# A change to a kernel

A Trainium2 kernel in raw Bass for eight cores. Each change is traced through the code before it is run; then its result is given, and at the end why.

## The inputs

From the reference program:

~~~python
kernel_name = 'mk_decoder_postln_d2_seqx_r8_d0ede3'
~~~

The reference program's inputs, by name, type and shape, before any split over the cores:

~~~text
x: float32 [16, 64, 512]
ctx_4096: float32 [16, 64, 512]
L0_attn_weight_qkv: float32 [6144, 512]
L0_attn_weight_proj: float32 [512, 4096]
L0_xattn_Wq: float32 [512, 512]
L0_xattn_bq: float32 [512]
L0_xattn_Wk: float32 [512, 512]
L0_xattn_bk: float32 [512]
L0_xattn_Wv: float32 [512, 512]
L0_xattn_bv: float32 [512]
L0_xattn_interference: float32 [16, 4, 4]
L0_xattn_amp: float32 [1]
L0_xattn_Wo: float32 [512, 512]
L0_xattn_bo: float32 [512]
L0_ffn_W_base: float32 [512, 512]
L0_ffn_b_base: float32 [512]
L0_ffn_W_router: float32 [8, 512]
L0_ffn_b_router: float32 [8]
L0_ffn_lora_A: float32 [8, 512, 16]
L0_ffn_lora_B: float32 [8, 16, 512]
L1_attn_Wq: float32 [4096, 512]
L1_attn_Wk: float32 [1024, 512]
L1_attn_Wv: float32 [1024, 512]
L1_attn_Wo: float32 [512, 4096]
L1_xattn_Wq: float32 [512, 512]
L1_xattn_bq: float32 [512]
L1_xattn_Wk: float32 [512, 128]
L1_xattn_bk: float32 [128]
L1_xattn_Wv: float32 [512, 128]
L1_xattn_bv: float32 [128]
L1_xattn_Wo: float32 [512, 512]
L1_xattn_bo: float32 [512]
L1_ffn_router_w: float32 [512, 16]
L1_ffn_router_b: float32 [16]
L1_ffn_router_bias: float32 [16]
L1_ffn_ew1: float32 [16, 512, 128]
L1_ffn_eb1: float32 [16, 128]
L1_ffn_ew2: float32 [16, 512, 128]
L1_ffn_eb2: float32 [16, 128]
L1_ffn_ew3: float32 [16, 128, 512]
L1_ffn_eb3: float32 [16, 512]
L1_ffn_sw1: float32 [512, 256]
L1_ffn_sb1: float32 [256]
L1_ffn_sw2: float32 [512, 256]
L1_ffn_sb2: float32 [256]
L1_ffn_sw3: float32 [256, 512]
L1_ffn_sb3: float32 [512]
~~~

## The kernel

This version passes the check below. Parts that the changes do not touch are left out, as marked.

~~~python
from contextlib import ExitStack
import numpy as np
import concourse.bass as bass
from concourse import mybir
F32 = mybir.dt.float32
F32R = mybir.dt.float32r
ALU = mybir.AluOpType
ACT = mybir.ActivationFunctionType
AX = mybir.AxisListType
CORES = 8
P = 128
SEQ_A, SEQ_B, DM = 16, 64, 512
BATCHES = SEQ_A // CORES
KC = DM // P
GROUPS, QPG, HD = 8, 4, 128
HEADS = GROUPS * QPG
SB = SEQ_B
KEYS = SEQ_A * SEQ_B
PAIR_KEYS = 2 * SEQ_A
PAIRS = SEQ_B // 2
QUARTERS = 4
QUARTER_PAIRS = PAIRS // QUARTERS
JS = PAIRS // 4
EPS = 1e-5
MASKED = -1e30
BLOCK = 1024
# ... lines 27 to 30 left out
def wait(engine, semaphore, value):
    if value > 0:
        engine.wait_ge(semaphore, value)
def three_pass(pe, out, s_hi, s_lo, m_hi, m_lo, start, stop):
    pe.matmul(out, s_hi, m_hi, start=start, stop=False, skip_group_check=True)
    pe.matmul(out, s_hi, m_lo, start=False, stop=False, skip_group_check=True)
    return pe.matmul(out, s_lo, m_hi, start=False, stop=stop, skip_group_check=True)
# ... lines 38 to 41 left out
class WeightStream:
    def __init__(self, nc, ctx, flat):
        self.nc, self.flat = nc, flat
        self.raw = ctx.enter_context(nc.sbuf_tensor("w_raw", [P, RAW_SLOTS, BLOCK], F32))
        self.w_hi = ctx.enter_context(nc.sbuf_tensor("w_hi", [P, SPLIT_SLOTS, BLOCK], F32R))
        self.w_lo = ctx.enter_context(nc.sbuf_tensor("w_lo", [P, SPLIT_SLOTS, BLOCK], F32R))
# ... lines 48 to 52 left out
    def block(self, width, used_by, split=False):
        n = len(self.widths)
        self.widths.append(width)
        self.used_by.append(used_by)
        self.offset.append(self.offset[-1] + P * width)
        if split:
            self.split_at[n] = len(self.split)
            self.split.append(n)
        return n
# ... lines 62 to 72 left out
    def high(self, act, n):
# ... lines 74 to 77 left out
        self.nc.scalar.copy(self.w_hi[:, m % SPLIT_SLOTS, 0:w], self.raw[:, n % RAW_SLOTS, 0:w]).then_inc(self.hi_done, 1)
# ... lines 79 to 91 left out
    def columns(self, n, start, stop):
        return self.raw[:, n % RAW_SLOTS, start:stop]
class Core:
    def __init__(self, nc, ctx, d):
        self.nc, self.d = nc, d
        sb = lambda name, shape, dt=F32: ctx.enter_context(nc.sbuf_tensor(name, shape, dt))
        self.stream = WeightStream(nc, ctx, d["weights"])
# ... lines 99 to 102 left out
        self.bank = ctx.enter_context(nc.psum_tensor("banks", [P, 8, 512], F32))
        self.sem = lambda name: nc.alloc_semaphore(name=name)
        self.norm_semaphores = [self.sem("norm_" + name) for name in Norm.NAMES]
        self.cross_semaphores = [self.sem("cross_" + name) for name in CrossAttention.NAMES]
        self.still = sb("still", [P, P])
        self.still_set = self.sem("still_set")
        self.eps = sb("eps", [P, 1])
        self.eps_set = self.sem("eps_set")
        self.ident_loaded = self.sem("ident_loaded")
        self.ctx_loaded = self.sem("ctx_loaded")
    def project(self, pe, out, blocks, n, start=True, stop=True, source=None, chunks=range(KC)):
        x = self.xT if source is None else source
        per_block = KC // len(blocks)
        for k in chunks:
            if k % per_block == 0:
                self.stream.ready(pe, blocks[k // per_block])
            col = k % per_block * n
            mm = pe.matmul(out, x[:, k, :], self.stream.columns(blocks[k // per_block], col, col + n),
                           start=start and k == 0, stop=stop and k == KC - 1, skip_group_check=True)
        return mm
    def busy(self, pe, b, n):
        for _ in range(n):
            pe.matmul(self.bank[:, b, 0:P], self.still[:], self.still[:], start=True, stop=True, skip_group_check=True)
    def residual(self, pe, out, start):
        return pe.matmul(out, self.ident[:], self.x[:], start=start, stop=False, skip_group_check=True)
class Norm:
    CHAIN = 6
    HALF = DM // 2
    NAMES = ("step", "dev_done", "normed", "turned", "x_front_done", "x_back_done")
    def __init__(self, core, ctx, name, i, out_bank, turn_banks, out_done):
        self.core, self.nc, self.i = core, core.nc, i
        sb = lambda n, shape: ctx.enter_context(core.nc.sbuf_tensor(f"{name}_{n}", shape, F32))
# ... lines 135 to 140 left out
    def rows(self, dve):
# ... lines 142 to 157 left out
        for h in range(2):
            half = slice(h * self.HALF, (h + 1) * self.HALF)
            nc.vector.tensor_scalar(x[:, half], self.out[:, half], self.mv[:, 0:1], self.rstd[:, 0:1],
                                    ALU.subtract, ALU.mult).then_inc(self.normed, 1)
    def root(self, act, after=None):
# ... lines 163 to 168 left out
    def turn(self, pe):
        for h in range(2):
            pe.wait_ge(self.normed, 2 * self.i + h + 1)
            for k in range(KC // 2):
                col = h * self.HALF + k * P
                mm = pe.transpose(self.turn_banks[h][:, k * P:(k + 1) * P], self.core.x[:, col:col + P], self.core.ident[:])
            mm.then_inc(self.turned, 1)
    def front(self, act):
        act.wait_ge(self.turned, 2 * self.i + 1)
        self.nc.scalar.copy(self.halves(self.core.xT, 0), self.turn_banks[0]).then_inc(self.x_front_done, 1)
# ... lines 179 to 184 left out
class Constants:
    def __init__(self, core, ctx, name, widths, rows={}):
        self.d = {n: core.d[f"{name}_{n}"] for n in widths}
        self.rows = rows
        self.tensors = {n: ctx.enter_context(core.nc.sbuf_tensor(f"{name}_{n}", [rows.get(n, P), w], F32)) for n, w in widths.items()}
        self.semaphore = core.sem(f"{name}_small_loaded")
        self.loaded = (self.semaphore, 16 * len(widths))
    def load(self, sp):
        for n, to in self.tensors.items():
            src = self.d[n]
            if n not in self.rows and src.shape[0] == 1:
                src = src.broadcast_to([P, src.shape[1]])
            sp.dma_start(to[:], src).then_inc(self.semaphore, 16)
    def __getitem__(self, n):
        return self.tensors[n]
class ColumnAttention:
    def __init__(self, core, ctx):
        self.core, self.nc = core, core.nc
        sb = lambda name, shape, dt=F32, where=ctx: where.enter_context(core.nc.sbuf_tensor(f"l0a_{name}", shape, dt))
        sem = lambda name: core.sem(f"l0a_{name}")
        self.mask = sb("mask", [P, P])
        self.sT = sb("sT", [P, 2, 2, P])
# ... lines 207 to 213 stand in the diff
        self.xkT = sb("xkT", [P, KC, KEYS])
# ... lines 215 to 227 stand in the diff
            if g == 0:
                self.wq[g] = [block(DM, (self.q_done, 1)) for _ in range(KC)]
                continue
            first = block(BLOCK, (self.q_done, g + 1))
# ... lines 232 to 238 stand in the diff
                self.wv.append(block(BLOCK, (self.o_done, g + 2)))
            if g > 0:
                self.wo[g - 1] = [block(BLOCK, (self.out_done, 2 * g - 1 + h), split=True) for h in range(2)]
        self.wo[GROUPS - 1] = [block(BLOCK, (self.out_done, 2 * GROUPS - 1 + h), split=True) for h in range(2)]
        self.last = (self.out_done, 2 * GROUPS)
    def sync(self, sp):
        core, d = self.core, self.core.d
        sp.dma_start(core.xT[:].rearrange("p k n -> p (k n)"), d["xqT"]).then_inc(self.xq_loaded, 16)
        core.stream.load(sp, self.wq[5][1] + 1)
        for k in range(KC):
            sp.dma_start(self.xkT[:, k, :], d["xkT"][:, k * KEYS:(k + 1) * KEYS]).then_inc(self.keys_loaded, 16)
        sp.dma_start(core.ident[:], d["ident"]).then_inc(core.ident_loaded, 16)
        sp.dma_start(self.mask[:], d["mask0"]).then_inc(self.mask_loaded, 16)
        core.stream.load(sp, self.wq[GROUPS - 1][1] + 1)
        sp.dma_start(core.x[:], d["x_rows"]).then_inc(self.x_loaded, 16)
# ... lines 254 to 259 stand in the diff
            wait(pe, self.qT_lo_done, g - 1)
            per_block = KC // len(self.wq[g])
            for k in range(KC):
                n = self.wq[g][k // per_block]
                if k % per_block == 0:
                    stream.ready(pe, n)
                for h in range(QPG):
                    col = k % per_block * DM + h * HD
                    mm = pe.matmul(bank[:, g % 2, h * P:(h + 1) * P], stream.columns(n, col, col + HD), core.xT[:, k, :],
                                   start=k == 0 and h == 0, stop=k == KC - 1, skip_group_check=True)
            mm.then_inc(self.q_done, 1)
        def absorb(g):
            pe.wait_ge(self.qT_lo_done, g + 1)
            stream.ready(pe, self.wk[g // 2])
            for c in range(KC):
                wait(pe, (self.qk_even_done, self.qk_odd_done)[c % 2], 2 * (g - 1) + c // 2 + 1)
                col = g % 2 * DM + c * P
                w_hi, w_lo = stream.halves(self.wk[g // 2], col, col + P)
# ... lines 278 to 286 stand in the diff
                                   start=c == 0, stop=c == KC - 1, skip_group_check=True, tile_position=(0, i * PAIR_KEYS))
            if j == 1:
                mm.then_inc(self.scores_done, 1)
        def turn_scores(q):
            if q == 0:
                pe.wait_ge(core.ident_loaded, 16)
            pe.wait_ge(self.masked, q + 1)
            wait(pe, self.shifted, q - 1)
            for j in range(2):
                mm = pe.transpose(bank[:, 2 + q % 2, j * P:(j + 1) * P], self.sT[:, q % 2, j, :], core.ident[:])
            mm.then_inc(self.scores_turned, 1)
        def turn_probs(q):
            pe.wait_ge(self.prob_ready, q + 1)
            for j in range(2):
                mm = pe.transpose(bank[:, self.prob_bank(q), j * P:(j + 1) * P],
# ... lines 302 to 329 stand in the diff
                               start=n == 0, stop=n == KC - 1, skip_group_check=True)
            mm.then_inc(self.o_done, 1)
        def output(g):
            pe.wait_ge(self.o_lo_done, g + 1)
            for h in range(QPG):
                if h % 2 == 0:
# ... lines 336 to 351 left out
        pe.wait_ge(self.qk_odd_done, 2 * GROUPS)
        scores(0, 0)
        scores(0, 1)
        for q in range(1, QUARTERS):
            scores(q, 0)
            turn_scores(q - 1)
# ... lines 358 to 384 stand in the diff
    def absorbed_keys(self, g, c):
        to = self.qk[:, c, :, QPG * g:QPG * (g + 1)]
        return to, self.core.bank[:, 4 + c, :].rearrange("p (h t) -> p t h", h=QPG)
    def next_outputs(self, g):
        blocks = [n for pair in self.wo.values() for n in pair]
        return blocks[2:3] if g == 0 else blocks[2 * g + 1:2 * g + 3]
    def scalar(self, act):
        nc, bank, stream = self.nc, self.core.bank, self.core.stream
        def read_absorbed(g):
            for c in (1, 3):
                act.wait_ge(self.absorbed, KC * g + c + 1)
                nc.scalar.copy(*self.absorbed_keys(g, c)).then_inc(self.qk_odd_done, 1)
        for g in range(GROUPS):
            act.wait_ge(self.q_done, g + 1)
            wait(act, self.absorbed, KC * (g - 1))
            nc.scalar.copy(self.qT_hi[:, g % 2], bank[:, g % 2, :]).then_inc(self.qT_hi_done, 1)
            if g % 2 == 0:
                stream.high(act, self.wk[g // 2])
            if g > 0:
                read_absorbed(g - 1)
        read_absorbed(GROUPS - 1)
        def exponent(q):
            act.wait_ge(self.shifted, q + 1)
# ... lines 408 to 429 stand in the diff
        for g in range(GROUPS):
            act.wait_ge(self.o_done, g + 1)
            wait(act, self.out_done, 2 * (g - 1))
            nc.scalar.copy(*self.by_row(self.oT_hi, g)).then_inc(self.o_hi_done, 1)
            for n in self.next_outputs(g):
                stream.high(act, n)
    def vector_queries(self, dve):
        nc, bank, stream = self.nc, self.core.bank, self.core.stream
# ... lines 438 to 451 left out
    def vector_softmax(self, dve):
        nc, bank = self.nc, self.core.bank
        def mask_scores(q):
            dve.wait_ge(self.scores_done, q + 1)
            wait(dve, self.scores_turned, q - 1)
            nc.vector.tensor_tensor(self.sT[:, q % 2], bank[:, q % 2, 0:2 * P].rearrange("p (j n) -> p j n", j=2),
                                    bcast(self.mask[:], 1, 2), ALU.add).then_inc(self.masked, 1)
        def shift(q):
            scores = bank[:, 2 + q % 2, 0:2 * P].rearrange("p (a b) -> p a b", b=PAIR_KEYS)
            dve.wait_ge(self.scores_turned, q + 1)
            nc.vector.tensor_reduce(self.top[:, q], scores, AX.X, ALU.max).then_inc(self.top_done, 1)
            dve.wait_ge(self.top_done, q + 1)
            nc.vector.tensor_tensor(self.prob[:, q], scores, bcast(self.top[:, q], 2, PAIR_KEYS), ALU.subtract).then_inc(self.shifted, 1)
        def row_totals(q):
            dve.wait_ge(self.exp_done, q + 1)
# ... lines 467 to 503 stand in the diff
        for n in self.wo[0]:
            stream.low(dve, n)
        for g in range(GROUPS):
            dve.wait_ge(self.o_hi_done, g + 1)
            to, src = self.by_row(self.oT_lo, g)
            nc.vector.tensor_tensor(to, src, self.by_row(self.oT_hi, g)[0].bitcast(F32), ALU.subtract).then_inc(self.o_lo_done, 1)
            for n in self.next_outputs(g):
                stream.low(dve, n)
# ... lines 512 to 518 stand in the diff
class CrossAttention:
    NAMES = ("mix_step", "k_done", "v_done", "q_done", "v_read", "kT_done", "vT_done", "qT_done", "k_mixed", "v_mixed", "q_mixed", "k_ready",
             "q_ready", "zeroed", "v_masked", "scores_done", "top_done", "shifted", "exp_done", "total_done",
             "inv_done", "prob_ready", "prob_turned", "probT_ready", "av_done", "o_done", "out_done",
             "x_biased")
    def __init__(self, core, ctx, name, mixed, before, small, mix=None):
        self.core, self.nc, self.mixed, self.before, self.small, self.mix = core, core.nc, mixed, before, small, mix
# ... lines 526 to 531 left out
        sb = lambda n, shape, dt=F32: ctx.enter_context(core.nc.sbuf_tensor(f"{name}_{n}", shape, dt))
# ... lines 533 to 539 left out
        self.probT = sb("probT", [P, 2, 4, P])
# ... lines 541 to 548 left out
        (self.mix_step, self.k_done, self.v_done, self.q_done, self.v_read, self.kT_done, self.vT_done, self.qT_done, self.k_mixed, self.v_mixed,
         self.q_mixed, self.k_ready, self.q_ready, self.zeroed, self.v_masked, self.scores_done, self.top_done, self.shifted,
         self.exp_done, self.total_done, self.inv_done, self.prob_ready, self.prob_turned, self.probT_ready, self.av_done,
         self.o_done, self.out_done, self.x_biased) = core.cross_semaphores
        self.once, self.past, self.norm = (1, 0, 0) if mixed else (2, DM // 32 // 2, 3)
        block = core.stream.block
        self.wk = [block(BLOCK, (self.k_done, self.once)) for _ in range(2)]
        self.wv = [block(BLOCK, (self.v_done, self.once)) for _ in range(2)] if mixed else [block(KC * P, (self.v_done, self.once))]
        self.wq = [block(BLOCK, (self.q_done, self.once)) for _ in range(2)]
        self.wo = [block(BLOCK, (self.out_done, self.once)) for _ in range(2)]
        self.last = (self.out_done, self.once)
    def unit(self, w, i):
        return w // 2, slice(w // 2 * self.unit_rows, (w // 2 + 1) * self.unit_rows), 2 * (w % 2) + i
    def project_turned(self, pe, b, blocks, source, chunks=range(KC)):
        for k in chunks:
            if k % 2 == 0:
                self.core.stream.ready(pe, blocks[k // 2])
            for f in range(KC):
                col = k % 2 * DM + f * P
                mm = pe.matmul(self.core.bank[:, b, f * P:(f + 1) * P], self.core.stream.columns(blocks[k // 2], col, col + P),
                               source[:, k, :], start=k == 0 and f == 0, stop=k == KC - 1, skip_group_check=True)
        return mm
    def project_keys(self, pe):
        core = self.core
# ... lines 573 to 575 left out
        core, bank = self.core, self.core.bank
# ... lines 577 to 582 left out
    def mix_keys(self, pe):
        bank = self.core.bank
        pe.wait_ge(self.mix_step, 1 + 2 * KC)
        pe.wait_ge(self.kT_done, self.once)
        for c in range(KC):
            mm = pe.matmul(bank[:, 0, c * P:(c + 1) * P], self.mix[:, c, :], self.KT[:, c, :], start=True, stop=True, skip_group_check=True)
        mm.then_inc(self.k_mixed, 1)
    def mix_values(self, pe):
        bank = self.core.bank
        pe.wait_ge(self.vT_done, self.once)
        for c in range(KC):
            mm = pe.matmul(bank[:, 6, c * P:(c + 1) * P], self.VT[:, c, :], self.mix[:, c, :], start=True, stop=True, skip_group_check=True)
        mm.then_inc(self.v_mixed, 1)
    def tensor(self, pe):
        core, bank = self.core, self.core.bank
        queries = self.Qmix if self.mixed else self.QT
        pP, pO = bank[:, 4, :], bank[:, 6, :].rearrange("p (c n) -> p c n", c=KC)
        def scores(w):
            wait(pe, self.shifted, self.past + w - 3)
            for i in range(2):
                _, r, c = self.unit(w, i)
                for b in range(2):
                    mm = pe.matmul(bank[b * SB:(b + 1) * SB, w % 4, i * 4 * SB:(i + 1) * 4 * SB],
                                   queries[r, c, b * SB:(b + 1) * SB], self.Kmask[r, c, :, b * SB:(b + 1) * SB],
                                   start=True, stop=True, skip_group_check=True, tile_position=(r.start, b * SB))
            mm.then_inc(self.scores_done, 1)
        def turn_probs(w):
            pe.wait_ge(self.prob_ready, self.past + w + 1)
            wait(pe, self.probT_ready, self.past + w)
            for i in range(4):
                mm = pe.transpose(pP[:, i * P:(i + 1) * P], self.prob[:, w % 4, 2 * i:2 * i + 2, :].rearrange("p a b -> p (a b)"), core.ident[:])
            mm.then_inc(self.prob_turned, 1)
        def attend(w):
# ... lines 616 to 618 left out
            for i in range(2):
                _, r, c = self.unit(w, i)
                for b in range(2):
                    for pair in range(2):
                        col = pair * DM + c * P
                        mm = pe.matmul(pO[r, c, b * SB:(b + 1) * SB], self.Vmask[:, b, col + r.start:col + r.stop],
                                       self.probT[:, w % 2, 2 * i + pair, b * SB:(b + 1) * SB],
                                       start=pair == 0, stop=pair == 1, skip_group_check=True, tile_position=(0, r.start))
            mm.then_inc(self.av_done, 1)
        self.project_turned(pe, 2, self.wq, core.xT).then_inc(self.q_done, 1)
        if self.mixed:
# ... lines 630 to 632 left out
            for c in range(KC):
                mm = pe.matmul(bank[:, 7, c * P:(c + 1) * P], self.mix[:, c, :], self.QT[:, c, :], start=True, stop=True, skip_group_check=True)
# ... lines 635 to 655 left out
        nc, bank, stream = self.nc, self.core.bank, self.core.stream
# ... lines 657 to 666 left out
    def scalar_values(self, act):
        nc = self.nc
        act.wait_ge(self.zeroed, self.once)
        act.wait_ge(*((self.v_mixed, 1) if self.mixed else (self.v_read, 1)))
        for b in range(2):
            for m2 in range(2):
                ins = nc.scalar.copy(*self.masked_v(b, m2))
        ins.then_inc(self.v_masked, 1)
    def masked_v(self, b, m2):
        D, width = self.D, DM + 2 * self.D
        rows = self.Vmask[m2 * SB:(m2 + 1) * SB, b, D * m2:D * m2 + 2 * width]
        to = rows.rearrange("p (pair q) -> p pair q", pair=2)[:, :, 0:DM].rearrange("p pair (k r) -> p pair k r", r=4 * D)
        if self.mixed:
            v = self.core.bank[b * SB:(b + 1) * SB, 6, :]
            src = v.rearrange("p (k pair m d) -> p pair k m d", pair=2, m=2, d=D)[:, :, :, m2]
# ... lines 682 to 684 left out
        return to[:, :, :, 0:D], src
    def scalar(self, act):
        nc, core, bank, stream = self.nc, self.core, self.core.bank, self.core.stream
# ... lines 688 to 690 left out
        def read_probT(w):
            act.wait_ge(self.prob_turned, self.past + w + 1)
            wait(act, self.av_done, self.past + w - 1)
            nc.scalar.copy(self.probT[:, w % 2].rearrange("p i n -> p (i n)"), bank[:, 4, :]).then_inc(self.probT_ready, 1)
        def exponent(w):
            act.wait_ge(self.shifted, self.past + w + 1)
            nc.scalar.activation(self.prob[:, w % 4], self.prob[:, w % 4], ACT.Exp, scale=self.scale).then_inc(self.exp_done, 1)
        for w in range(3):
            exponent(w)
        for w in range(self.W):
            read_probT(w)
            if w + 3 < self.W:
                exponent(w + 3)
        act.wait_ge(self.av_done, self.past + self.W)
        nc.scalar.copy(self.oT[:].rearrange("p c n -> p (c n)"), bank[:, 6, :]).then_inc(self.o_done, 1)
    def vector_context(self, dve):
        nc, bank = self.nc, self.core.bank
# ... lines 708 to 716 left out
        nc, core = self.nc, self.core
# ... lines 718 to 726 left out
    def add_bias(self, to, b, i):
        return self.nc.vector.tensor_tensor(to[:], self.core.bank[:, b, :].rearrange("p (c n) -> p c n", c=KC),
                                            bcast(self.biases[:, i], 2, P), ALU.add)
    def vector(self, dve):
        nc, core, bank = self.nc, self.core, self.core.bank
# ... lines 732 to 736 left out
        def soften(ahead, behind):
# ... lines 738 to 741 left out
            if behind is not None:
                dve.wait_ge(self.exp_done, self.past + behind + 1)
                nc.vector.tensor_reduce(self.total[:, behind % 4], self.prob[:, behind % 4], AX.X, ALU.add).then_inc(self.total_done, 1)
            if behind is not None:
                dve.wait_ge(self.total_done, self.past + behind + 1)
                wait(dve, self.prob_ready, self.past + behind - 3)
                nc.vector.reciprocal(self.inv[:, behind % 4], self.total[:, behind % 4]).then_inc(self.inv_done, 1)
            if ahead is not None:
                dve.wait_ge(self.top_done, self.past + ahead + 1)
                wait(dve, self.prob_turned, self.past + ahead - 3)
                nc.vector.tensor_tensor(self.prob[:, ahead % 4], scores, bcast(self.top[:, ahead % 4], 2, SB),
                                        ALU.subtract).then_inc(self.shifted, 1)
        for w in range(self.W + 1):
            soften(w if w < self.W else None, w - 1 if w > 0 else None)
    def gpsimd(self, pool, norm_before):
        nc, core, stream = self.nc, self.core, self.core.stream
        pool.wait_ge(*self.before)
        nc.gpsimd.memset(self.Vmask[:], 0.0).then_inc(self.zeroed, 1)
# ... lines 760 to 762 left out
        for w in range(self.W):
            pool.wait_ge(self.inv_done, self.past + w + 1)
            nc.gpsimd.tensor_tensor(self.prob[:, w % 4], self.prob[:, w % 4], bcast(self.inv[:, w % 4], 2, SB),
                                    ALU.mult).then_inc(self.prob_ready, 1)
class LowRankExperts:
    def __init__(self, core, ctx, name, before, small):
        self.core, self.nc, self.before, self.small = core, core.nc, before, small
        sb = lambda n, shape, dt=F32: ctx.enter_context(core.nc.sbuf_tensor(f"{name}_{n}", shape, dt))
        sem = lambda n: core.sem(f"{name}_{n}")
# ... lines 772 to 776 left out
        (self.x_biased, self.low_rank_done, self.step, self.hw_done, self.hw_turned, self.hwT_done,
         self.base_done, self.out_done) = map(sem, names)
        block = core.stream.block
        self.w_low = [block(BLOCK, (self.low_rank_done, 1))]
        self.w_base = [block(BLOCK, (self.base_done, 1)) for _ in range(2)]
        self.w_up = block(DM, (self.out_done, 1))
        self.last = (self.out_done, 1)
    def tensor(self, pe):
        core, bank, stream = self.core, self.core.bank, self.core.stream
# ... lines 786 to 793 left out
        pe.matmul(bank[:, 7, :], self.hwT[:], stream.columns(self.w_up, 0, DM), start=False, stop=True,
                  skip_group_check=True).then_inc(self.out_done, 1)
    def scalar(self, act):
        nc, bank = self.nc, self.core.bank
        act.wait_ge(self.hw_turned, 1)
        nc.scalar.copy(self.hwT[:], bank[:, 1, 0:P]).then_inc(self.hwT_done, 1)
    def vector(self, dve):
        nc, bank = self.nc, self.core.bank
# ... lines 802 to 818 left out
        nc, core = self.nc, self.core
# ... lines 820 to 822 left out
class RowAttention:
    NQK = (QPG + 1) * P
    def __init__(self, core, ctx, before, small):
        self.core, self.nc, self.before, self.small = core, core.nc, before, small
        sb = lambda name, shape, dt=F32: ctx.enter_context(core.nc.sbuf_tensor(f"l1a_{name}", shape, dt))
        sem = lambda name: core.sem(f"l1a_{name}")
# ... lines 829 to 834 left out
        self.probT = sb("probT", [P, 2, 2, P])
        self.oT_hi, self.oT_lo = [sb(n, [P, 2, QPG, P], F32R) for n in ("oT_hi", "oT_lo")]
        names = ("mask_rounded", "wq_used", "proj_done", "rope_read", "rope_done", "v_done", "scores_done", "top_done", "shifted", "exp_done",
                 "total_done", "inv_done", "prob_ready", "prob_turned", "probT_done", "av_done", "o_hi_done", "o_lo_done", "out_done")
        (self.mask_rounded, self.wq_used, self.proj_done, self.rope_read, self.rope_done, self.v_done, self.scores_done, self.top_done, self.shifted,
         self.exp_done, self.total_done, self.inv_done, self.prob_ready, self.prob_turned, self.probT_done, self.av_done,
         self.o_hi_done, self.o_lo_done, self.out_done) = map(sem, names)
        block = core.stream.block
        self.wq, self.wkv, self.wo = {}, {}, {}
        for g in range(GROUPS + 2):
            if g < GROUPS:
                self.wq[g] = [block(BLOCK, (self.wq_used, 2 * g + h + 1)) for h in range(2)]
                self.wkv[g] = block(BLOCK, (self.proj_done, g + 1))
            if g >= 2:
                self.wo[g - 2] = [block(BLOCK, (self.out_done, 2 * (g - 2) + h + 1), split=True) for h in range(2)]
# ... lines 850 to 853 left out
    def tensor(self, pe, cross):
        core, bank, stream = self.core, self.core.bank, self.core.stream
        def project(g):
            to, n = self.projected(g), self.NQK
            before = {1: 0, 2: 1}.get(g, g)
            wait(pe, self.rope_read, before)
            wait(pe, self.v_done, before)
            for k in range(KC):
                if k % 2 == 0:
                    stream.ready(pe, self.wq[g][k // 2])
                for h in range(QPG):
                    col = k % 2 * DM + h * HD
                    mm = pe.matmul(to[:, h * P:(h + 1) * P], stream.columns(self.wq[g][k // 2], col, col + HD), core.xT[:, k, :],
                                   start=k == 0 and h == 0, stop=k == KC - 1, skip_group_check=True)
# ... lines 868 to 870 left out
            for k in range(KC):
                col = k * 2 * HD
                pe.matmul(to[:, n - P:n], stream.columns(self.wkv[g], col, col + HD), core.xT[:, k, :],
                          start=k == 0, stop=k == KC - 1, skip_group_check=True)
                mm = pe.matmul(to[:, n:n + HD], core.xT[:, k, :], stream.columns(self.wkv[g], col + HD, col + 2 * HD),
                               start=False, stop=k == KC - 1, skip_group_check=True)
            mm.then_inc(self.proj_done, 1)
        def scores(g):
            pe.wait_ge(self.rope_done, g + 1)
            wait(pe, self.shifted, g)
# ... lines 881 to 889 left out
        def turn_probs(g):
            pe.wait_ge(self.prob_ready, g + 1)
            wait(pe, self.probT_done, g)
# ... lines 893 to 895 left out
            mm.then_inc(self.prob_turned, 1)
        def attend(g):
            pe.wait_ge(self.probT_done, g + 1)
            pe.wait_ge(self.v_done, max(g + 1, 2))
            wait(pe, self.o_lo_done, g)
            for b in range(2):
                for odd in range(2):
                    rows = slice(odd * SB, (odd + 1) * SB)
                    to = bank[:, 2 + odd, 0:2 * P].rearrange("p (j b n) -> p j b n", j=2, b=2)[:, :, b, :]
# ... lines 905 to 941 left out
    def scalar(self, act, cross):
        nc, bank, stream = self.nc, self.core.bank, self.core.stream
        def read_v(g):
            act.wait_ge(self.rope_read, g + 1)
            wait(act, self.av_done, 2 * (g - 2))
# ... lines 947 to 949 left out
            nc.scalar.copy(self.v[SB:P, g % 3, 1, :], v[0:SB]).then_inc(self.v_done, 1)
        def read_attended(g):
            act.wait_ge(self.av_done, 2 * (g + 1))
            wait(act, self.out_done, 2 * (g - 1))
            nc.scalar.copy(*self.attended(self.oT_hi, g)).then_inc(self.o_hi_done, 1)
        act.wait_ge(*self.small.loaded)
        nc.scalar.copy(self.mask_r[:], self.small["mask"][:])
        nc.scalar.copy(self.ident_r[:], self.core.ident[:]).then_inc(self.mask_rounded, 1)
        read_v(0)
        read_v(1)
        for g in range(GROUPS):
            if g > 0:
                read_attended(g - 1)
            act.wait_ge(self.shifted, g + 1)
# ... lines 964 to 966 left out
            act.wait_ge(self.prob_turned, g + 1)
            wait(act, self.av_done, 2 * (g - 1))
            nc.scalar.copy(self.probT[:, g % 2].rearrange("p j n -> p (j n)"), bank[:, 5, 0:2 * P]).then_inc(self.probT_done, 1)
# ... lines 970 to 974 left out
    def vector(self, dve, cross):
        nc, bank, stream = self.nc, self.core.bank, self.core.stream
        mid, times = HD // 2, 2 * (QPG + 1)
        def rope(g):
            dve.wait_ge(self.proj_done, g + 1)
            wait(dve, self.rope_done, g - 1)
# ... lines 981 to 985 left out
        def low_attended(g):
            dve.wait_ge(self.o_hi_done, g + 1)
            to, src = self.attended(self.oT_lo, g)
            nc.vector.tensor_tensor(to, src, self.attended(self.oT_hi, g)[0].bitcast(F32), ALU.subtract).then_inc(self.o_lo_done, 1)
# ... lines 990 to 992 left out
        for g in range(GROUPS):
# ... lines 994 to 999 left out
            wait(dve, self.prob_turned, g - 1)
            nc.vector.tensor_tensor(self.prob[:, g % 2], scores, bcast(self.top[:, g % 2], 2, SB), ALU.subtract).then_inc(self.shifted, 1)
            dve.wait_ge(self.exp_done, g + 1)
            nc.vector.tensor_reduce(self.total[:, g % 2], self.prob[:, g % 2], AX.X, ALU.add).then_inc(self.total_done, 1)
            dve.wait_ge(self.total_done, g + 1)
            wait(dve, self.prob_ready, g - 1)
            nc.vector.reciprocal(self.inv[:, g % 2], self.total[:, g % 2]).then_inc(self.inv_done, 1)
# ... lines 1007 to 1011 left out
    def gpsimd(self, pool):
        nc = self.nc
        def rope_add(g):
            pool.wait_ge(self.rope_read, g + 1)
            wait(pool, self.scores_done, g - 1)
# ... lines 1017 to 1019 left out
        for g in range(GROUPS):
            pool.wait_ge(self.inv_done, g + 1)
            nc.gpsimd.tensor_tensor(self.prob[:, g % 2], self.prob[:, g % 2], bcast(self.inv[:, g % 2], 2, SB),
                                    ALU.mult).then_inc(self.prob_ready, 1)
            if g + 2 < GROUPS:
                rope_add(g + 2)
class RoutedExperts:
    STEPS = 1 + E1 // QUAD
    def __init__(self, core, ctx, name, before, small):
        self.core, self.nc, self.before, self.small = core, core.nc, before, small
        sb = lambda n, shape, dt=F32: ctx.enter_context(core.nc.sbuf_tensor(f"{name}_{n}", shape, dt))
        sem = lambda n: core.sem(f"{name}_{n}")
# ... lines 1032 to 1041 left out
        (self.x_biased, self.r_done, self.step, self.exp_done, self.gate_turned, self.gateT_read, self.h_done,
         self.a1_done, self.a2_done, self.silu_done, self.hid_done, self.h_turned, self.hT_done, self.y_done) = map(sem, names)
        block = core.stream.block
# ... lines 1045 to 1053 left out
    def columns(self, s):
        return (slice(0, 2 * P), 2 * P) if s == 0 else (slice(2 * P + (s - 1) * DM, 2 * P + s * DM), DM)
    def tensor(self, pe):
        core, bank, stream = self.core, self.core.bank, self.core.stream
        def hidden(s):
            wait(pe, self.a1_done, s - 1)
            wait(pe, self.a2_done, s - 1)
# ... lines 1061 to 1065 left out
        def turn_hidden(s):
            pe.wait_ge(self.hid_done, s + 1)
            wait(pe, self.hT_done, s - 1)
# ... lines 1069 to 1099 left out
    def scalar(self, act):
        nc, bank = self.nc, self.core.bank
        act.wait_ge(self.step, 3)
        nc.scalar.activation(self.score[:], self.score[:], ACT.Exp).then_inc(self.exp_done, 1)
        for s in range(self.STEPS):
# ... lines 1105 to 1108 left out
            wait(act, self.y_done, s - 1)
            nc.scalar.copy(self.hT[:, s % 2, 0:n], bank[:, 4 + s % 2, 0:n]).then_inc(self.hT_done, 1)
            if s == 1:
                act.wait_ge(self.gate_turned, 1)
                nc.scalar.copy(self.gateT[:], bank[0:E1, 6, P:2 * P]).then_inc(self.gateT_read, 1)
    def vector(self, dve):
        nc, bank = self.nc, self.core.bank
# ... lines 1116 to 1128 left out
        def biased(s):
            col, n = self.columns(s)
            h1, h2 = (bank[:, 0, 0:n], bank[:, 0, n:2 * n]) if s == 0 else (bank[:, s % 2, :], bank[:, 2 + s % 2, :])
            dve.wait_ge(self.h_done, 2 * s + 2)
            wait(dve, self.hid_done, s - 1)
            nc.vector.tensor_tensor(self.a1[:, s % 2, 0:n], h1, self.b1[:, col], ALU.add).then_inc(self.a1_done, 1)
            nc.vector.tensor_tensor(self.a2[:, s % 2, 0:n], h2, self.b2[:, col], ALU.add).then_inc(self.a2_done, 1)
        def product(s):
            dve.wait_ge(self.silu_done, s + 1)
            dve.wait_ge(self.a2_done, s + 1)
            wait(dve, self.h_turned, s - 1)
# ... lines 1140 to 1176 left out
        nc, core = self.nc, self.core
# ... lines 1178 to 1180 left out
def build(nc, d, out):
    with ExitStack() as ctx:
        core = Core(nc, ctx, d)
# ... lines 1184 to 1209 left out
        stored = core.sem("stored")
        stream = core.stream
# ... lines 1212 to 1403 left out
def _lay_out(inputs):
# ... lines 1405 to 1409 left out
    for layer in range(2):
        o, to = f"L{layer}_xattn_", f"x{layer}_"
# ... lines 1412 to 1435 left out
def kernel(**inputs):
# ... lines 1437 to 1445 left out
    rows = [res["out_0_dram"].reshape(BATCHES, SEQ_B, DM) for res in r.results]
    return np.concatenate(rows, axis=0)
~~~

## The check

Each version is built for the chip and then run in the instruction-level simulator with its race detector on. The run must end, and the outputs must be finite and agree with the reference within bounds. A version can fail by a data race, a semaphore race, a deadlock, NaN or inf, wrong values, a read of memory that it has not written, or a refusal by the build. The simulator fills memory that was never written with NaN and refuses most reads of bytes that still belong to an earlier tile.

## Change 1, to the kernel above

~~~diff
--- before.py
+++ after.py
@@ -207,7 +207,7 @@
         self.prob = sb("prob", [P, QUARTERS, QUARTER_PAIRS, PAIR_KEYS])
         self.top, self.total, self.inv = [sb(n, [P, QUARTERS, QUARTER_PAIRS]) for n in ("top", "total", "inv")]
         self.oT_hi, self.oT_lo = [sb(n, [P, 2, QPG, P], F32R) for n in ("oT_hi", "oT_lo")]
-        self.pbd = sb("pbd", [P, JS, 2, P])
+        self.probT = sb("probT", [P, JS, P])
         with ExitStack() as early:
             self.qk = sb("qk", [P, KC, P, HEADS], F32, early)
         self.u = sb("u", [P, KC, HEADS, P])
@@ -215,13 +215,13 @@
         self.qT_hi, self.qT_lo = [sb(n, [P, 2, QPG * P], F32R) for n in ("qT_hi", "qT_lo")]
         names = ("xq_loaded", "mask_loaded", "keys_loaded", "x_loaded", "q_done", "qT_hi_done", "qT_lo_done", "absorbed",
                  "qk_even_done", "qk_odd_done", "scores_done", "masked", "scores_turned", "top_done", "shifted", "exp_done",
-                 "total_done", "inv_done", "prob_ready", "zeroed", "prob_turned", "pbd_front_done", "pbd_back_done",
+                 "total_done", "inv_done", "prob_ready", "prob_turned", "probT_done",
                  "u_front_done", "u_back_done", "o_done", "o_hi_done", "o_lo_done", "out_done")
         (self.xq_loaded, self.mask_loaded, self.keys_loaded, self.x_loaded, self.q_done, self.qT_hi_done, self.qT_lo_done, self.absorbed,
          self.qk_even_done, self.qk_odd_done, self.scores_done, self.masked, self.scores_turned, self.top_done, self.shifted, self.exp_done,
-         self.total_done, self.inv_done, self.prob_ready, self.zeroed, self.prob_turned, self.pbd_front_done, self.pbd_back_done,
+         self.total_done, self.inv_done, self.prob_ready, self.prob_turned, self.probT_done,
          self.u_front_done, self.u_back_done, self.o_done, self.o_hi_done, self.o_lo_done, self.out_done) = map(sem, names)
-        self.averaged = {b: sem(f"averaged{b}") for b in (4, 5, 6, 7)}
+        self.averaged = [sem(f"averaged{i}") for i in range(4)]
         block = core.stream.block
         self.wq, self.wk = {}, {}
         for g in range(GROUPS):
@@ -232,7 +232,7 @@
             if g % 2 == 1:
                 self.wk[g // 2] = block(BLOCK, (self.absorbed, KC * (g + 1)), split=True)
             self.wq[g] = [first, block(BLOCK, (self.q_done, g + 1))]
-        self.rows = [block(BLOCK, (self.averaged[5], 2 * (i + 1))) for i in range(JS // 2)]
+        self.rows = [block(BLOCK, (self.averaged[3], 2 * (i + 1))) for i in range(JS // 2)]
         self.wv, self.wo = [], {}
         for g in range(GROUPS):
             if g % 2 == 0:
@@ -254,6 +254,8 @@
         sp.dma_start(core.ctx_raw[:].rearrange("p k n -> p (k n)"), d["ctxT"]).then_inc(core.ctx_loaded, 16)
     def prob_bank(self, q):
         return (4, 5, 0, 1)[q]
+    def average_bank(self, j, i):
+        return i if j >= 2 and j % 2 == 0 else 4 + i
     def tensor(self, pe):
         core, bank, stream = self.core, self.core.bank, self.core.stream
         def query(g):
@@ -278,9 +280,9 @@
                 three_pass(pe, bank[:, 4 + c, :], w_hi, w_lo, self.qT_hi[:, g % 2], self.qT_lo[:, g % 2], True, True).then_inc(self.absorbed, 1)
         def scores(q, j):
             wait(pe, self.masked, q - 1)
-            for i in range(4):
-                pair = QUARTER_PAIRS * q + 4 * j + i
-                for c in range(KC):
+            for c in range(KC):
+                for i in range(4):
+                    pair = QUARTER_PAIRS * q + 4 * j + i
                     mm = pe.matmul(bank[i * PAIR_KEYS:(i + 1) * PAIR_KEYS, q % 2, j * P:(j + 1) * P],
                                    self.xkT[:, c, pair * PAIR_KEYS:(pair + 1) * PAIR_KEYS],
                                    self.qk[:, c, 4 * pair:4 * pair + 4, :].rearrange("p t h -> p (t h)"),
@@ -302,28 +304,31 @@
                                   self.prob[:, q, 4 * j:4 * j + 4, :].rearrange("p a b -> p (a b)"), core.ident[:])
             mm.then_inc(self.prob_turned, 1)
         def average(j):
+            pe.wait_ge(self.probT_done, 2 if j < 2 else QUARTERS)
             if j % 2 == 0:
-                pe.wait_ge(self.pbd_front_done, j // 2 + 1)
-                pe.wait_ge(self.pbd_back_done, j // 2 + 1)
                 stream.ready(pe, self.rows[j // 2])
-            for c in (2, 3, 0, 1):
-                for r in range(2):
-                    b, rows = 4 + 2 * (c // 2) + r, slice(64 * r, 64 * (r + 1))
-                    if c % 2 == 0:
-                        wait(pe, self.u_back_done if c == 2 else self.u_front_done, 2 * (j - 1) + r + 1)
-                    col = j % 2 * DM + c * P
-                    mm = pe.matmul(bank[:, b, c % 2 * 2 * P:(c % 2 + 1) * 2 * P], stream.columns(self.rows[j // 2], col, col + P)[rows],
-                                   self.pbd[rows, j].rearrange("p i n -> p (i n)"), start=True, stop=True,
-                                   skip_group_check=True, tile_position=(64 * r, 0))
-                    if c % 2 == 1:
-                        mm.then_inc(self.averaged[b], 1)
+            if j == 2:
+                pe.wait_ge(self.shifted, QUARTERS)
+            else:
+                read = 1 if j == 1 else j - 1
+                wait(pe, self.u_front_done, 2 * read if j > 0 else 0)
+                wait(pe, self.u_back_done, 2 * read if j > 0 else 0)
+            for c in range(KC):
+                for i in range(4):
+                    rows, col = slice(i * PAIR_KEYS, (i + 1) * PAIR_KEYS), j % 2 * DM + c * P
+                    mm = pe.matmul(bank[:, self.average_bank(j, i), c * P:(c + 1) * P],
+                                   stream.columns(self.rows[j // 2], col, col + P)[rows], self.probT[rows, j, :],
+                                   start=c == 0, stop=c == KC - 1, skip_group_check=True, tile_position=(i * PAIR_KEYS, 0))
+                    if c == KC - 1:
+                        mm.then_inc(self.averaged[i], 1)
         def values(g):
             wait(pe, self.o_lo_done, g - 1)
             if g % 2 == 0:
                 stream.ready(pe, self.wv[g // 2])
+            if g == 0:
+                pe.wait_ge(self.u_back_done, 2 * JS)
+                pe.wait_ge(self.u_front_done, 2 * JS)
             for n, k in enumerate((2, 3, 0, 1)):
-                if g == 0 and k % 2 == 0:
-                    pe.wait_ge(self.u_back_done if k == 2 else self.u_front_done, 2 * JS)
                 col = g % 2 * DM + k * P
                 mm = pe.matmul(bank[:, g % 2, :], stream.columns(self.wv[g // 2], col, col + P),
                                self.u[:, k, QPG * g:QPG * (g + 1), :].rearrange("p h n -> p (h n)"),
@@ -358,27 +363,25 @@
             if q >= 2:
                 turn_probs(q - 2)
             scores(q, 1)
+        turn_scores(3)
+        average(0)
         turn_probs(2)
-        average(0)
-        turn_scores(3)
-        for j in range(1, 4):
-            average(j)
         turn_probs(3)
-        for j in range(4, JS):
+        for j in range(1, JS):
             average(j)
         pe.wait_ge(self.x_loaded, 16)
+        pe.wait_ge(self.u_back_done, 2 * (JS - 1))
         core.residual(pe, bank[:, 2, :], True)
         values(0)
         for g in range(GROUPS):
             if g + 1 < GROUPS:
                 values(g + 1)
             output(g)
-    def diagonal(self, q, i):
-        r = slice(i * PAIR_KEYS, (i + 1) * PAIR_KEYS)
-        return self.pbd[r, 2 * q:2 * q + 2, i % 2, :], self.core.bank[r, self.prob_bank(q), 0:2 * P].rearrange("p (j n) -> p j n", j=2)
-    def averages(self, j, c, r):
-        to = self.u[:, c:c + 2, :, 16 * j + 8 * r:16 * j + 8 * (r + 1)]
-        return to, self.core.bank[:, 4 + 2 * (c // 2) + r, :].rearrange("p (c n h) -> p c h n", c=2, h=HEADS)
+    def turned_probs(self, q):
+        return self.probT[:, 2 * q:2 * q + 2, :], self.core.bank[:, self.prob_bank(q), 0:2 * P].rearrange("p (j n) -> p j n", j=2)
+    def averages(self, j, i):
+        to = self.u[:, :, :, 16 * j + 4 * i:16 * j + 4 * (i + 1)]
+        return to, self.core.bank[:, self.average_bank(j, i), :].rearrange("p (c n h) -> p c h n", c=KC, h=HEADS)
     def by_row(self, oT, g):
         to = oT[:, g % 2].rearrange("p h (s b) -> p h s b", s=BATCHES)
         return to, self.core.bank[:, g % 2, :].rearrange("p (h b s) -> p h s b", h=QPG, s=BATCHES)
@@ -408,22 +411,20 @@
             nc.scalar.activation(self.prob[:, q], self.prob[:, q], ACT.Exp, scale=float(HD) ** -0.5).then_inc(self.exp_done, 1)
         def read_probs(q):
             act.wait_ge(self.prob_turned, q + 1)
-            nc.scalar.copy(*self.diagonal(q, 0))
-            nc.scalar.copy(*self.diagonal(q, 1)).then_inc(self.pbd_front_done, 1)
+            nc.scalar.copy(*self.turned_probs(q)).then_inc(self.probT_done, 1)
         def read_averages(j):
-            for r in range(2):
-                act.wait_ge(self.averaged[4 + r], j + 1)
-                nc.scalar.copy(*self.averages(j, 0, r)).then_inc(self.u_front_done, 1)
-        act.wait_ge(self.zeroed, 1)
-        for q in range(3):
+            for i in (0, 1):
+                act.wait_ge(self.averaged[i], j + 1)
+                nc.scalar.copy(*self.averages(j, i)).then_inc(self.u_front_done, 1)
+        exponent(0)
+        for q in range(1, QUARTERS):
             exponent(q)
-            read_probs(q)
+            if q < 3:
+                read_probs(q - 1)
         read_averages(0)
-        exponent(3)
-        for j in range(1, 4):
-            read_averages(j)
+        read_probs(2)
         read_probs(3)
-        for j in range(4, JS):
+        for j in range(1, JS):
             read_averages(j)
         for n in self.wo[0]:
             stream.high(act, n)
@@ -467,37 +468,19 @@
             nc.vector.tensor_reduce(self.total[:, q], self.prob[:, q], AX.X, ALU.add).then_inc(self.total_done, 1)
             dve.wait_ge(self.total_done, q + 1)
             nc.vector.reciprocal(self.inv[:, q], self.total[:, q]).then_inc(self.inv_done, 1)
-        def read_probs(q):
-            dve.wait_ge(self.prob_turned, q + 1)
-            nc.vector.tensor_copy(*self.diagonal(q, 2))
-            nc.vector.tensor_copy(*self.diagonal(q, 3)).then_inc(self.pbd_back_done, 1)
         def read_averages(j):
-            for r in range(2):
-                dve.wait_ge(self.averaged[6 + r], j + 1)
-                nc.vector.tensor_copy(*self.averages(j, 2, r)).then_inc(self.u_back_done, 1)
+            for i in (2, 3):
+                dve.wait_ge(self.averaged[i], j + 1)
+                nc.vector.tensor_copy(*self.averages(j, i)).then_inc(self.u_back_done, 1)
         dve.wait_ge(self.mask_loaded, 16)
-        dve.wait_ge(self.zeroed, 1)
         mask_scores(0)
         shift(0)
-        row_totals(0)
-        mask_scores(1)
-        shift(1)
-        read_probs(0)
-        row_totals(1)
-        mask_scores(2)
-        shift(2)
-        read_probs(1)
-        row_totals(2)
-        mask_scores(3)
-        read_probs(2)
-        read_averages(0)
-        shift(3)
-        read_averages(1)
-        row_totals(3)
-        read_averages(2)
-        read_averages(3)
-        read_probs(3)
-        for j in range(4, JS):
+        for q in range(1, QUARTERS):
+            mask_scores(q)
+            row_totals(q - 1)
+            shift(q)
+        row_totals(QUARTERS - 1)
+        for j in range(JS):
             read_averages(j)
     def vector_values(self, dve):
         nc, stream = self.nc, self.core.stream
@@ -512,7 +495,6 @@
     def gpsimd(self, pool):
         nc = self.nc
         nc.gpsimd.memset(self.core.eps[:], EPS).then_inc(self.core.eps_set, 1)
-        nc.gpsimd.memset(self.pbd[:], 0.0).then_inc(self.zeroed, 1)
         for q in range(QUARTERS):
             pool.wait_ge(self.inv_done, q + 1)
             nc.gpsimd.tensor_tensor(self.prob[:, q], self.prob[:, q], bcast(self.inv[:, q], 2, PAIR_KEYS), ALU.mult).then_inc(self.prob_ready, 1)
~~~

### Trace

1. The diff, hunk by hunk.
   - Buffers: `pbd [P, JS, 2, P]` becomes `probT [P, JS, P]`. With JS = 32 // 4 = 8 this goes from 8 KiB to 4 KiB per partition.
   - Semaphores: `zeroed`, `pbd_front_done` and `pbd_back_done` go, `probT_done` comes, and `averaged` becomes a list of four.
   - `rows` blocks are released by `averaged[3]` instead of `averaged[5]`.
   - `average_bank` is new: banks 0-3 for even j >= 2, else 4-7.
   - `scores`: c becomes the outer loop and i the inner.
   - `average`: four 32-row tiles, one bank each, with new waits. `values(0)` waits for both u counters first.
   - PE order: `turn_scores(3)`, `average(0)`, `turn_probs(2)`, `turn_probs(3)`, averages 1-7, then a `u_back_done` wait before `residual`.
   - `turned_probs` and `averages(j, i)` are new views. ACT, DVE and Pool sequences are reordered, and the Pool memset goes.

2. Space and names. The buffer shrinks by 4 KiB, so no sum is needed. `u` still follows `early`, where `qk` lived, and both hold 4·128·32 floats. The name list and the unpacking list carry the same replacements in the same places. The removed memset supplied the zeros off the diagonal of `pbd`; does `probT` need zeros? `turned_probs(q)` writes all 128 partitions of `probT[:, 2q:2q+2, :]`, and q = 0..3 covers j = 0..7, so every byte is written.

3. `scores` with c outer. For q=0, j=0 the sequence is c=0: i=0..3 with start, then c=1..3 without. Do four open groups in bank 0 clear each other? Outputs lie on partitions 32i to 32i+31, one quadrant each. The Trainium skill's PSUM page gives the cleared region as the bank times the quadrants written, and says groups in different quadrants are independent. At j=1 the start clears only bits; the finished j=0 columns keep their data. Order over c within each group is unchanged, so sums match.

4. Meaning of `average`. A scores output is [32 keys, (t h)], and `turn_probs` gives [(i key), (t h)] for pair 8q+4j'+i. With J = 2q+j', `average` multiplies key rows 32i..32i+31 of the block by `probT[rows, J, :]`, giving [feature, (t h)]. The tokens are 4·pair = 16J+4i, exactly the slice `16 * j + 4 * i` in `averages`. The source is (c n h) = 4·4·32 = 512, and the target is [P, 4, 32, 4]. Shapes agree.

5. Accumulation bits in `average`. Each i has its own bank. c=0 has start and clears the 2 KiB bank; c=1..3 write columns 128c onwards, whose bits are clear, so they overwrite. The output spans 128 partitions, so all quadrants are cleared. Do different row tiles meet in a bank? Bank i or 4+i always pairs with row tile i, so four tiles write four banks. Operands both start at 32i, matching `tile_position=(i * PAIR_KEYS, 0)`.

6. PSUM reuse, early part. `average(0)` takes banks 4-7. Bank 4 holds probs of q=0 and bank 5 those of q=1; `probT_done >= 2` means ACT has read both. Banks 6-7 last held absorbed keys; `qk_odd_done >= 16` covers the ACT read of 7. The matching even wait is not printed at this place, but the diff leaves it and its consumer untouched. `turn_probs(2)` writes bank 0 after `prob_ready >= 3`, which follows the masking of q=2 through shift, exponent, total and Pool. `turn_probs(3)` in bank 1 follows likewise. `turn_scores(3)` in bank 3 waits for `shifted >= 2`, so `shift(1)` is finished there.

7. PSUM reuse, averages.
   - j=1: banks 4-7, read=1, both counters >= 2, so average 0 was read on all four banks.
   - j=2: banks 0-3; `probT_done >= 4` frees 0 and 1, and `shifted >= 4` frees 2 and 3.
   - j=3: banks 4-7, read=2, counters >= 4, so average 1 was read.
   - j=4: banks 0-3, read=3, counters >= 6, so average 2 was read.
   - j=7: read=6, counters >= 12, so average 5 was read.
   Each counter rises by 2 per j on one engine, and those engines run FIFO, so the thresholds name definite reads.

8. Exit. `residual` starts bank 2, last used by i=2 of average 6. DVE increments `u_back_done` twice per j, so 14 means j=6 is read. `values(0)` writes bank 0 and reads its group's heads of `u` for every k and token; both counters at 16 cover that. The removed per-k waits are replaced by this earlier pair.

9. Does any chain close on itself? DVE: mask 1 needs `scores_done` 2, and PE reaches it after `turn_scores(0)`, which needs mask 0 and the loaded identity. `row_totals(0)` then lets Pool make `prob_ready` 1, so `turn_probs(0)` in PE's q=2 trip proceeds; `shift(1)` follows `turn_scores(1)`, which precedes it. The q=3 trip repeats this: `turn_probs(1)` needs `row_totals(1)`, which DVE does before `shift(2)`, while `turn_scores(2)` comes before `turn_probs(1)` on PE. ACT reads probs 0 after exponent 1 and probs 1 after exponent 2, so `average(0)` gets its 2. Next `turn_scores(3)` leads to shift 3, exponent 3 and `row_totals(3)`. ACT's `read_averages(0)` waits on `average(0)`, already ahead of `turn_probs(2)`. `probT_done` reaches 4 before `average(2)` needs it. No cycle.

10. Aliasing of `u` over `qk`. The first u write waits for `averaged[i] >= 1`; every scores matmul precedes `average(0)` on PE, and the tensor engine page says matmuls start and complete in program order. So qk is dead. The release on `averaged[3]`, incremented by c=3, i=3, is the last matmul of each average, so the weight slot is refilled only after its final read.

11. Vector and scalar hazards. ACT and DVE write disjoint u slices (i 0-1 against 2-3) and read different banks. `mask_scores(q)` keeps its `scores_turned` wait for `sT[q % 2]`; `prob`, `top`, `total` and `inv` have one slot per quarter. All new copies are fp32 from PSUM to SBUF on ACT or DVE.

12. Weighing. Nothing printed leaves an unordered access, an open cycle or a wrong index. The riskiest new access is average 2 moving into banks 0-3; `pe.wait_ge(self.shifted, QUARTERS)` with `probT_done >= 4` closes it. Forecast: the version passes.

Verdict before the run: it passes the check (chance of passing: 88 in 100).

### Result

The version passed the check. It also gave the right result on a Trainium2 chip.

## Why change 1 passed

A near version failed with a data race:

~~~text
PsumBankConflict: PSUM bank conflict (core 0): PE WRITE(banks) and the earlier Activation READ(banks) both use PSUM bank 5, partitions 0-31, and nothing orders them: the earlier instruction is Activation instruction #33 and engine PE is only synchronized with Activation instructions through #31.
Prior Instruction I-2383 : ACT TensorCopy wait:S[l0a_prob_turned]>=2 out=[dt.float32@l0a_probT_set+256:[[1024, 128], [1, 256]]] in=[dt.float32@banks_set+2560:[[4096, 128], [1, 256]]]  update:S[l0a_probT_done]++1
[cut]
~~~

From that version to this one:

~~~diff
--- before.py
+++ after.py
@@ -305,5 +305,5 @@
             mm.then_inc(self.prob_turned, 1)
         def average(j):
-            pe.wait_ge(self.probT_done, j // 2 + 1 if j < 2 else max(j // 2 + 1, QUARTERS if j == 2 else 0))
+            pe.wait_ge(self.probT_done, 2 if j < 2 else QUARTERS)
             if j % 2 == 0:
                 stream.ready(pe, self.rows[j // 2])
~~~

The place most easily broken is the first use of the average banks. `average_bank(0, i)` is `4 + i`, so `average(0)` writes banks 4 to 7, while `prob_bank` puts the turned probabilities of quarters 0 and 1 in banks 4 and 5. ACT drains them with `read_probs`, one `probT_done` each. `average(0)` therefore needs both reads: `pe.wait_ge(self.probT_done, 2 if j < 2 else QUARTERS)`.

In the near version the wait at j=0 was `j // 2 + 1` = 1, so only bank 4 was covered. The message names the rest: PE WRITE in bank 5 against Activation #33, which waits for `l0a_prob_turned` >= 2, reads `banks_set+2560` (5 · 512) and writes `probT_set+256` (2 · 128). That is `read_probs(1)`. PE was synchronized only through #31. ACT issues `read_probs(0)`, `exponent(2)` and `read_probs(1)` one after another, so #31 is the copy of quarter 0.

The deciding rule comes from the message and the PSUM page: accesses by two engines to one bank and quadrant must be ordered. The page says the chip raises `PSUM_COLLISION` and does not stall. The near version on a chip: not run.

Later reuse holds too. `average(2)` takes banks 0 to 3 after `probT_done` 4 and `shifted` 4, and subsequent averages wait on both `u` counters.

The trace in hindsight. Step 6 decided it: banks 4 and 5 hold quarters 0 and 1, and `probT_done >= 2` means both are read, exactly the order whose absence failed the near version. Step 7's thresholds recount correctly: 2, 6 and 12 at j = 1, 4 and 7. One slip does not touch the verdict: step 1 says that the Pool sequence is reordered, but the diff only removes its `pbd` memset and leaves the rest in order. Step 6 leaned on left-out lines for the even keys in banks 4 and 6; the pass, in simulator and on chip, settles that doubt. Step 12 ranked `average(2)` as riskiest, whereas the near version broke at bank 5, which step 6 had already closed.

To carry over. When a change makes a group of matmuls write several PSUM banks where other data was staged, check that the waits ahead of it cover the last reader of every one of those banks, not only of the data the matmuls consume.
